# A change to a kernel

A Trainium2 kernel in Tile for eight cores. Each change is traced through the code before it is run; then its result is given, and at the end why.

## The inputs

From the reference program:

~~~python
kernel_name = 'mk_seq_postln_d2_jaxref_r4_bee1ac'
~~~

The reference program's inputs, by name, type and shape, before any split over the cores:

~~~text
L0_attn_x: bfloat16 [4, 1024, 512]
L0_attn_wq: bfloat16 [512, 512]
L0_attn_wk: bfloat16 [512, 512]
L0_attn_wv: bfloat16 [512, 512]
L0_attn_wo: bfloat16 [512, 512]
L0_attn_bo: bfloat16 [512]
L0_ffn_W1: bfloat16 [2048, 512]
L0_ffn_b1: bfloat16 [2048]
L0_ffn_W2: bfloat16 [512, 2048]
L0_ffn_b2: bfloat16 [512]
L1_attn_Wq: bfloat16 [512, 512]
L1_attn_bq: bfloat16 [512]
L1_attn_Wk: bfloat16 [512, 512]
L1_attn_bk: bfloat16 [512]
L1_attn_Wv: bfloat16 [512, 512]
L1_attn_bv: bfloat16 [512]
L1_attn_Wo: bfloat16 [512, 512]
L1_attn_bo: bfloat16 [512]
L1_ffn_W0: bfloat16 [2048, 512]
L1_ffn_bias0: bfloat16 [2048]
L1_ffn_W1: bfloat16 [512, 2048]
L1_ffn_bias1: bfloat16 [512]
~~~

## The kernel

This version passes the check below. Parts that the changes do not touch are left out, as marked.

~~~python
import math
import numpy as np
from concourse import mybir, bass
from concourse.libnrt import get_dma_mask_from_physical, PhysicalAddress, logical_to_physical_core_id
F32 = mybir.dt.float32
BF = mybir.dt.bfloat16
FP16 = mybir.dt.float16
ALU = mybir.AluOpType
AF = mybir.ActivationFunctionType
AX = mybir.AxisListType
GROUPS = [list(range(8))]
ALL8 = ("core_a", "core_b", "hbm")
def input_shard_spec():
    return {
        "L0_attn_x": (("core_a", "core_b"), None, None),
        "L0_attn_wq": (None, "hbm"),
        "L0_attn_wk": (None, "hbm"),
        "L0_attn_wv": (None, "hbm"),
        "L0_ffn_W1": (ALL8, None),
        "L0_ffn_W2": (None, ALL8),
        "L1_attn_Wq": (ALL8, None),
        "L1_attn_Wk": (ALL8, None),
# ... lines 23 to 27 left out
class Peers:
    def __init__(self, tc):
        self.tc = tc
    def arms(self):
        return self.tc.SwitchCoreId([mybir.EngineType.Pool], n=128)
    @staticmethod
    def target(arm, rank):
        d = logical_to_physical_core_id(
            arm.logical - arm.logical % 8 + rank, arm.node_id_4, trn_type="TRN2")
        mask = get_dma_mask_from_physical(int(arm) % 128, d)
        return PhysicalAddress.from_phys(d), mask
    @staticmethod
    def incoming(arm, ranks):
        n = 0
        base = arm.logical - arm.logical % 8
        for r in ranks:
            s = logical_to_physical_core_id(base + r, arm.node_id_4, trn_type="TRN2")
            d = logical_to_physical_core_id(arm.logical, arm.node_id_4, trn_type="TRN2")
            n += bin(get_dma_mask_from_physical(s, d)).count("1")
        return n
def kernel(tc, ins, outs):
    nc = tc.nc
    out = outs[0]
    pid = nc.partition_id()
    half = pid % 2
    PE, ACT, DVE, POOL, SP = nc.tensor, nc.scalar, nc.vector, nc.gpsimd, nc.sync
    SCALE = 1.0 / math.sqrt(32.0)
    MAGIC = 12582912.0
    peers = Peers(tc)
    decay = np.exp(-np.arange(1024, dtype=np.float64) / 1024.0)
    dk = decay.reshape(2, 2, 2, 128).transpose(1, 3, 0, 2).reshape(2, 128, 4)
    dec_dram = nc.inline_tensor(
        np.ascontiguousarray(np.concatenate([dk, 1e-6 / dk], axis=2).astype(np.float32)), name="decay_tab")
    eye = np.eye(128, dtype=np.float32)
    bf = mybir.dt.np(BF)
    eyeb_dram = nc.inline_tensor(eye.astype(bf), name="eyeb_tab")
    cm = np.where(np.arange(128)[:, None] <= np.arange(128)[None, :], 3.0e38, 0.0)
    cm_dram = nc.inline_tensor(np.ascontiguousarray(np.concatenate([cm, cm], axis=1)).astype(bf), name="cmask_tab")
    bm = np.zeros((128, 132), dtype=np.float32)
    for j in range(4):
        bm[j * 32:(j + 1) * 32, j * 32:(j + 1) * 32] = 1.0
        bm[j * 32:(j + 1) * 32, 128 + j] = 1.0
    f32_dram = nc.inline_tensor(np.ascontiguousarray(np.concatenate([eye, bm, bm], axis=1)), name="f32_tab")
    with tc.sbuf_pool(name="const", bufs=1) as cst, \
         tc.sbuf_pool(name="wts", bufs=1) as wp, \
         tc.psum_pool(name="ps", bufs=1) as pp, \
         tc.manual_schedule(engines={mybir.EngineType.PE, mybir.EngineType.Activation, mybir.EngineType.DVE}):
        at_cm = tc.sbuf_pool(name="attn", bufs=1)
        at = at_cm.__enter__()
        def psS(shape, dt, name):
            return pp.tile(shape, dt, tag="s", bufs=2, name=name)
        def psA(shape, dt, name):
            return pp.tile(shape, dt, tag="a", bufs=2, name=name)
        def psM(shape, dt, name):
            return pp.tile(shape, dt, tag="m", bufs=2, name=name)
        xin = at.tile([128, 8, 512], BF, name="xin")
        xd = ins["L0_attn_x"]
        def load_x(eng, t0, n):
            eng.dma_start(out=xin[:, t0:t0 + n, :],
                          in_=xd[0, t0 * 128:(t0 + n) * 128, :].rearrange("(t p) d -> p t d", p=128))
        wq = at.tile([128, 4, 256], BF, name="wq")
        wk = at.tile([128, 4, 256], BF, name="wk")
        wv = at.tile([128, 4, 256], BF, name="wv")
        w1n = at.tile([128, 2, 512], BF, name="w1n")
        w2n = at.tile([128, 4, 256], BF, name="w2n")
        qkn = wp.tile([128, 512], BF, name="qkn")
        von = wp.tile([128, 512], BF, name="von")
        f0n = wp.tile([128, 2, 512], BF, name="f0n")
        f1n = wp.tile([128, 4, 256], BF, name="f1n")
        identb = cst.tile([128, 128], BF, name="identb")
        cmask = cst.tile([128, 2, 128], BF, name="cmask")
        f32t = cst.tile([128, 392], F32, name="f32t")
        identf = f32t[:, 0:128]
        bmask = f32t[:, 128:392].rearrange("p (a b) -> p a b", a=2)
        def load_c(eng, tl, nm):
            eng.dma_start(out=tl[:], in_=ins[nm][:, :].rearrange("(c p) d -> p c d", p=128))
        load_x(SP, 0, 2)
        ACT.dma_start(out=identb[:], in_=eyeb_dram[:, :])
        load_x(ACT, 2, 2)
        load_c(SP, wk, "L0_attn_wk")
        load_c(ACT, wq, "L0_attn_wq")
        load_c(SP, w1n, "L0_ffn_W1")
        load_c(ACT, w2n, "L0_ffn_W2")
        load_c(SP, wv, "L0_attn_wv")
        SP.dma_start(out=f32t[:], in_=f32_dram[:, :])
        SP.dma_start(out=cmask[:].rearrange("p a b -> p (a b)"), in_=cm_dram[:, :])
        load_x(SP, 4, 2)
        load_x(SP, 6, 2)
        SP.dma_start(out=qkn[0:64, :], in_=ins["L1_attn_Wq"][:, :])
        SP.dma_start(out=qkn[64:128, :], in_=ins["L1_attn_Wk"][:, :])
        SP.dma_start(out=von[0:64, :], in_=ins["L1_attn_Wv"][:, :])
        SP.dma_start(out=von[64:128, :], in_=ins["L1_attn_Wo"][:, :])
        load_c(SP, f0n, "L1_ffn_W0")
        load_c(SP, f1n, "L1_ffn_W1")
        bst = cst.tile([36, 128], BF, name="bstage")
        SP.dma_start(out=bst[0:16, :], in_=ins["L0_ffn_b1"][:].rearrange("(c p) -> c p", p=128))
        SP.dma_start(out=bst[16:32, :], in_=ins["L1_ffn_bias0"][:].rearrange("(c p) -> c p", p=128))
        SP.dma_start(out=bst[32:36, :], in_=ins["L1_attn_bq"][:].rearrange("(c p) -> c p", p=128))
        wo = wp.tile([128, 4, 512], BF, name="wo")
        wod = ins["L0_attn_wo"]
        SP.dma_start(out=wo[:, 0:2, :], in_=wod[bass.ds(half * 256, 256), :].rearrange("(c p) d -> p c d", p=128))
        SP.dma_start(out=wo[:, 2:4, :], in_=wod[bass.ds(256 - half * 256, 256), :].rearrange("(c p) d -> p c d", p=128))
        xown = wp.tile([128, 4, 512], BF, name="xown")
        for q in range(2):
            SP.dma_start(out=xown[:, 2 * q:2 * q + 2, :],
                         in_=xd[0, bass.ds(half * 256 + q * 512, 256), :].rearrange("(t p) d -> p t d", p=128))
        brow = cst.tile([1, 5, 512], BF, name="brow")
        for i, nm in enumerate(("L0_attn_bo", "L1_attn_bk", "L1_attn_bv", "L1_attn_bo", "L1_ffn_bias1")):
            SP.dma_start(out=brow[:, i, :], in_=ins[nm][None, :])
        b2bc = cst.tile([128, 512], BF, name="b2bc")
        SP.dma_start(out=b2bc[:], in_=ins["L0_ffn_b2"][:].partition_broadcast(128))
        dtab = cst.tile([128, 8], F32, name="dtab")
        SP.dma_start(out=dtab[:], in_=dec_dram[bass.ds(half, 1), :, :].rearrange("o p c -> (o p) c"))
        ACT.preload_act_table_set("natural_log_exp_and_others")
        ones = cst.tile([128, 512], BF, name="ones")
        DVE.memset(ones[:], 1.0)
        onesf = cst.tile([128, 128], F32, name="onesf")
        DVE.memset(onesf[:], 1.0)
        epsc = cst.tile([128, 3], F32, name="epsc")
        DVE.memset(epsc[:, 0:1], 1e-5)
        DVE.memset(epsc[:, 1:2], MAGIC)
        DVE.memset(epsc[:, 2:3], -0.5)
        def warm(n):
            pw = psA([128, 512], F32, "warm")
            for _ in range(n):
                PE.matmul(pw[:], lhsT=ones[:, 0:128], rhs=ones[:], start=True, stop=True)
        warm(7)
        xT = at.tile([128, 4, 1024], BF, name="xT")
        QT = at.tile([128, 2, 1024], BF, name="QT")
        KT = at.tile([128, 2, 1024], BF, name="KT")
        V = at.tile([128, 8, 256], BF, name="V")
        def make_xT(t, eng):
            pt = psM([128, 4, 128], BF, "xtp")
            for c in range(4):
                PE.transpose(pt[:, c, :], xin[:, t, c * 128:(c + 1) * 128], identb[:])
            eng(xT[:, :, t * 128:(t + 1) * 128], pt[:])
        def proj_T(dst, w, g, hf, eng):
            ps = psM([128, 512], F32, "projT")
            for c in range(4):
                PE.matmul(ps[:], lhsT=w[:, c, g * 128:(g + 1) * 128],
                          rhs=xT[:, c, hf * 512:(hf + 1) * 512], start=(c == 0), stop=(c == 3))
            eng(dst[:, g, hf * 512:(hf + 1) * 512], ps[:])
        def proj_V(t0, eng):
            ps = psM([128, 2, 256], F32, "projV")
            for t in range(2):
                for c in range(4):
                    PE.matmul(ps[:, t, :], lhsT=xT[:, c, (t0 + t) * 128:(t0 + t + 1) * 128],
                              rhs=wv[:, c, :], start=(c == 0), stop=(c == 3))
            eng(V[:, t0:t0 + 2, :], ps[:])
        def gather(dst, src, stream):
            with tc.collective(replica_groups=GROUPS, stream=stream, shared_outs=[dst[:]], sems=1) as cc:
                inc = cc.remote_dma_broadcast_einops(dst[:], src[:], remote_sem=cc.sems[0], repeat="R p f -> S p R f")
                cc.wait_inc(cc.sems[0], inc, acquire=[dst[:]])
        am = cst.tile([128, 2], F32, name="am")
        amx = cst.tile([1, 2], F32, name="amx")
        amg = cst.tile([1, 8, 2], F32, name="amg")
        dl = cst.tile([1, 4], F32, name="dl")
        dlb = cst.tile([128, 4], F32, name="dlb")
        sh1 = wp.tile([128, 2048], BF, name="sh1")
        sh2 = wp.tile([128, 1024], BF, name="sh2")
        sh3 = wp.tile([128, 2048], BF, name="sh3")
        WF = wp.tile([128, 8, 2048], BF, name="WF")
        WA = wp.tile([128, 8, 1024], BF, name="WA")
        WG = wp.tile([128, 8, 2048], BF, name="WG")
        T = [at.tile([128, 1024], BF, name="T%d" % i) for i in range(2)]
        wflat = [w1n[:].rearrange("p a b -> p (a b)"), w2n[:].rearrange("p a b -> p (a b)")]
        cp = cst.tile([128, 4], F32, name="cp")
        cnts = cst.tile([1, 4], F32, name="cnts")
        cng = cst.tile([1, 8, 4], F32, name="cng")
        al = cst.tile([1, 4], F32, name="al")
        aln = cst.tile([1, 2, 2], F32, name="aln")
        alb = cst.tile([128, 4], F32, name="alb")
        bcolf = cst.tile([128, 36], F32, name="bcolf")
        def absmax(i):
            DVE.tensor_reduce(am[:, i:i + 1], wflat[i], axis=AX.X, op=ALU.max, apply_absolute_value=True)
        def absmax_send():
            pam = psM([1, 2, 128], F32, "pam")
            for i in range(2):
                PE.transpose(pam[:, i, :], am[:, i:i + 1], identf)
            DVE.tensor_reduce(amx[:], pam[:], axis=AX.X, op=ALU.max)
            gather(amg, amx, "amax")
        def thresholds():
            DVE.tensor_reduce(dl[:, 0:2], amg[:].rearrange("p r k -> p k r"), axis=AX.X, op=ALU.max)
            DVE.tensor_scalar(dl[:, 2:4], dl[:, 0:2], -0.05, None, op0=ALU.mult)
            DVE.tensor_scalar(dl[:, 0:2], dl[:, 0:2], 0.05, None, op0=ALU.mult)
            pdl = psM([128, 4], F32, "pdl")
            PE.matmul(pdl[:], lhsT=onesf[0:1, :], rhs=dl[:], start=True, stop=True)
            DVE.tensor_copy(dlb[:], pdl[:])
        def ternarize(i):
            A = at.tile([128, 1024], BF, name="mA")
            B = at.tile([128, 1024], BF, name="mB")
            DVE.tensor_scalar(A[:], wflat[i], dlb[:, i:i + 1], None, op0=ALU.is_gt)
            DVE.tensor_scalar(B[:], wflat[i], dlb[:, 2 + i:3 + i], None, op0=ALU.is_lt)
            DVE.tensor_tensor(T[i][:], A[:], B[:], op=ALU.subtract)
        def trans_block(dst_aps, src_aps, eng=None):
            pt = psM([128, len(src_aps), 128], BF, "wtp")
            for j, s in enumerate(src_aps):
                PE.transpose(pt[:, j, :], s, identb[:])
            (eng or DVE.tensor_copy)(dst_aps, pt[:])
        def wf1():
            trans_block(sh1[:, 0:1024].rearrange("p (c k) -> p c k", c=8),
                        [T[0][:, h * 512 + c * 128:h * 512 + (c + 1) * 128] for c in range(4) for h in range(2)])
        def wf2():
            trans_block(sh1[:, 1024:2048].rearrange("p (h k) -> p h k", h=8),
                        [T[1][:, o * 256 + h * 128:o * 256 + (h + 1) * 128] for h in range(2) for o in range(4)])
            gather(WF, sh1, "wf")
        s2 = sh2[:].rearrange("p (c m) -> p c m", c=4)
        def wa1():
            trans_block(s2[:, :, 0:128], [qkn[:, c * 128:(c + 1) * 128] for c in range(4)])
        def wa2():
            trans_block(s2[:, :, 128:256], [von[:, c * 128:(c + 1) * 128] for c in range(4)])
            gather(WA, sh2, "wa")
        def wg():
            trans_block(sh3[:, 0:1024].rearrange("p (c k) -> p c k", c=8),
                        [f0n[:, h, c * 128:(c + 1) * 128] for c in range(4) for h in range(2)], ACT.copy)
            trans_block(sh3[:, 1024:2048].rearrange("p (c k) -> p c k", c=8),
                        [f1n[:, o, h * 128:(h + 1) * 128] for h in range(2) for o in range(4)], ACT.copy)
            gather(WG, sh3, "wg")
        def count(i):
            P = at.tile([128, 1024], BF, name="mP")
            DVE.tensor_tensor_reduce(P[:], T[i][:], wflat[i], 1.0, 0.0, ALU.mult, ALU.add, cp[:, 2 * i:2 * i + 1])
            DVE.tensor_tensor_reduce(P[:], T[i][:], T[i][:], 1.0, 0.0, ALU.mult, ALU.add, cp[:, 2 * i + 1:2 * i + 2])
        def count_send():
            pc = psM([1, 4], F32, "pcnt")
            PE.matmul(pc[:], lhsT=onesf[:, 0:1], rhs=cp[:], start=True, stop=True)
            DVE.tensor_copy(cnts[:], pc[:])
            gather(cng, cnts, "cnt")
        def alphas():
            DVE.tensor_reduce(al[:], cng[:].rearrange("p r k -> p k r"), axis=AX.X, op=ALU.add)
            alv = al[:].rearrange("p (i k) -> p i k", k=2)
            DVE.tensor_scalar(aln[:, :, 1:2], alv[:, :, 1:2], 1.0, None, op0=ALU.max)
            DVE.reciprocal(aln[:, :, 1:2], aln[:, :, 1:2])
            DVE.tensor_tensor(aln[:, :, 0:1], alv[:, :, 0:1], aln[:, :, 1:2], op=ALU.mult)
            pal = psM([128, 4], F32, "pal")
            PE.matmul(pal[:], lhsT=onesf[0:1, :], rhs=aln[:].rearrange("p i k -> p (i k)"), start=True, stop=True)
            DVE.tensor_copy(alb[:], pal[:])
            pbc = psM([128, 36], BF, "pbc")
            PE.transpose(pbc[:], bst[:], identb[0:36, 0:36])
            DVE.tensor_copy(bcolf[:], pbc[:])
        x1 = wp.tile([128, 4, 512], FP16, name="x1")
        x1T = wp.tile([128, 4, 512], FP16, name="x1T")
        lnp = wp
        lnst = {}
        def ln_bn(src, k):
            st6 = lnp.tile([128, 6], F32, name="bst6", bufs=4)
            DVE.bn_stats(st6[:], src)
            mv = lnp.tile([128, 2], F32, name="bmv", bufs=4)
            DVE.bn_aggr(mv[:], st6[:])
            lnst[k] = [mv, lnp.tile([128, 1], F32, name="brs", bufs=4)]
        def ln_rs(k, how):
            mv, rs = lnst[k]
            if how == "lnexp":
                ACT.activation(rs[:], mv[:, 1:2], AF.Ln, bias=epsc[:, 0:1])
                ACT.activation(rs[:], rs[:], AF.Exp, scale=-0.5)
            elif how == "rsqrt":
                ACT.activation(rs[:], mv[:, 1:2], AF.Abs_reciprocal_sqrt, bias=epsc[:, 0:1])
            else:
                POOL.tensor_scalar(rs[:], mv[:, 1:2], 1e-5, None, op0=ALU.add)
                POOL.tensor_tensor(rs[:], rs[:], epsc[:, 2:3], op=ALU.pow)
        def ln_ap(dst, src, k):
            mv, rs = lnst[k]
            DVE.tensor_scalar(dst, src, mv[:, 0:1], rs[:], op0=ALU.subtract, op1=ALU.mult)
        def ln_all(dst, src, k, how):
            ln_bn(src, k)
            ln_rs(k, how)
            ln_ap(dst, src, k)
        def transp(dst, src, ident, dt, t, eng):
            pt = psM([128, 4, 128], dt, "trp")
            for c in range(4):
                PE.transpose(pt[:, c, :], src[:, c * 128:(c + 1) * 128], ident[:])
            eng(dst[:, :, t * 128:(t + 1) * 128], pt[:])
        identh = cst.tile([128, 128], FP16, name="identh")
        ctx = at.tile([128, 2, 2, 512], BF, name="ctx")
        cx = wp.tile([128, 2, 4, 256], BF, name="cx")
        def exchange_ctx(qh):
            with tc.collective(replica_groups=GROUPS, stream="ctx%d" % qh, shared_outs=[cx[:, qh, 2:4, :]], sems=1) as cc:
                for arm in peers.arms():
                    me = arm.logical % 8
                    pa, mask = peers.target(arm, me ^ 1)
                    cc.remote_dma(cx[:, qh, 2:4, :], ctx[:, qh, 1 - me % 2, :], remote_sem=cc.sems[0],
                                  pid=pa.pnc, routing_id=pa.rid, dma_engine_mask=mask)
                    cc.wait_inc(cc.sems[0], peers.incoming(arm, [me ^ 1]), acquire=[cx[:, qh, 2:4, :]])
            DVE.tensor_copy(cx[:, qh, 0:2, :].rearrange("p g w -> p (g w)"),
                            ctx[:, qh, bass.ds(half, 1), :].rearrange("p o w -> p (o w)"))
        wops = {}
        def wo_mm(t):
            q, w = t // 2, t % 2
            ps = wops[t] = psM([128, 512], F32, "wops")
            PE.matmul(ps[:], lhsT=ones[0:1, 0:128], rhs=brow[:, 0, :], start=True, stop=False)
            PE.matmul(ps[:], lhsT=identb[:], rhs=xown[:, t, :], start=False, stop=False)
            for c in range(4):
                PE.matmul(ps[:], lhsT=cx[:, q, c, w * 128:(w + 1) * 128], rhs=wo[:, c, :], start=False, stop=(c == 3))
        steps = [(qh, g, kb) for g in range(2) for qh in range(2) for kb in range(4 * qh + 4)]
        Pt = {}
        def scores(i, hp):
            qh, g, kb = steps[i]
            q0 = max(0, kb - 4 * qh) * 128
            st = psS([128, 2, 512], F32, "st")
            for hh in range(2):
                r = (hp * 2 + hh) * 32
                PE.matmul(st[:, hh, q0:512],
                          lhsT=KT[r:r + 32, g, kb * 128:(kb + 1) * 128],
                          rhs=QT[r:r + 32, g, qh * 512 + q0:(qh + 1) * 512],
                          start=True, stop=True, tile_position=(r, 0))
            P = at.tile([128, 2, 512], BF, name="P", bufs=6)
            ACT.activation(P[:, :, q0:512], st[:, :, q0:512], AF.Exp, scale=SCALE)
            Pt[i, hp] = P
        def causal(i):
            qh, g, kb = steps[i]
            if kb >= 4 * qh:
                q0 = (kb - 4 * qh) * 128
                for hp in range(2):
                    P = Pt[i, hp]
                    DVE.tensor_tensor(P[:, :, q0:q0 + 128], P[:, :, q0:q0 + 128], cmask[:], op=ALU.min)
        cur = {}
        def values(i):
            qh, g, kb = steps[i]
            q0 = max(0, kb - 4 * qh) * 128
            nkb = 4 * (qh + 1)
            if kb == 0:
                cur["acc"], cur["sm"] = psA([128, 512], F32, "acc"), psA([128, 512], F32, "sm")
            acc, sm = cur["acc"], cur["sm"]
            for h in range(4):
                PE.matmul(acc[h * 32:(h + 1) * 32, q0:512],
                          lhsT=V[:, kb, g * 128 + h * 32:g * 128 + (h + 1) * 32],
                          rhs=Pt[i, h // 2][:, h % 2, q0:512],
                          start=(kb == 0), stop=(kb == nkb - 1), tile_position=(0, h * 32))
            for h in range(4):
                PE.matmul(sm[h * 32:(h + 1) * 32, q0:512], lhsT=ones[:, 0:32],
                          rhs=Pt[i, h // 2][:, h % 2, q0:512],
                          start=(kb == 0), stop=(kb == nkb - 1), tile_position=(0, h * 32))
            if kb != nkb - 1:
                return None
            rec = at.tile([128, 512], F32, name="rec", bufs=2)
            ACT.activation(rec[:], sm[:], AF.Ln)
            ACT.activation(rec[:], rec[:], AF.Exp, scale=-1.0)
            src = acc
            if i + 1 < len(steps):
                src = at.tile([128, 512], F32, name="accS", bufs=2)
                DVE.tensor_copy(src[:], acc[:])
            def finish():
                cv = ctx[:, qh, :, :].rearrange("p a b -> p (a b)").rearrange("p (h g w) -> p h g w", h=2, g=2)
                DVE.tensor_tensor(cv[:, :, g, :], src[:].rearrange("p (h w) -> p h w", h=2),
                                  rec[:].rearrange("p (h w) -> p h w", h=2), op=ALU.mult)
            return finish
        dcopy, acopy = DVE.tensor_copy, ACT.copy
        def warmM(n):
            pw = psM([128, 512], F32, "warmM")
            for _ in range(n):
                PE.matmul(pw[:], lhsT=ones[:, 0:128], rhs=ones[:], start=True, stop=True)
        for t in range(4):
            make_xT(t, dcopy if t % 2 else acopy)
        proj_T(KT, wk, 0, 0, acopy)
        proj_T(QT, wq, 0, 0, acopy)
        absmax(0)
        absmax(1)
        fill = {
            0: [lambda: proj_V(0, dcopy)],
            1: [lambda: proj_V(2, dcopy), lambda: make_xT(4, dcopy)],
            2: [absmax_send, lambda: make_xT(5, dcopy), lambda: make_xT(6, dcopy), lambda: make_xT(7, dcopy),
                lambda: proj_T(QT, wq, 0, 1, dcopy)],
            4: [lambda: proj_T(KT, wk, 0, 1, dcopy)],
            5: [lambda: proj_V(4, dcopy)],
            6: [lambda: proj_V(6, dcopy), thresholds],
            7: [lambda: warmM(2), lambda: ternarize(0)],
            8: [lambda: proj_T(KT, wk, 1, 0, dcopy), lambda: ternarize(1)],
            9: [lambda: proj_T(QT, wq, 1, 0, dcopy)],
            10: [wf1, lambda: warmM(1)],
            11: [wf2, lambda: warmM(1)],
            12: [lambda: warmM(2), lambda: count(0)],
            13: [lambda: proj_T(QT, wq, 1, 1, dcopy)],
            14: [lambda: proj_T(KT, wk, 1, 1, dcopy), lambda: dcopy(identh[:], identb[:])],
            15: [lambda: warmM(2), lambda: count(1)],
            16: [lambda: warmM(2), count_send],
            17: [lambda: exchange_ctx(0), wa1, lambda: warmM(1)],
            18: [wa2, lambda: warmM(1)],
            19: [lambda: wo_mm(0), lambda: ln_bn(wops[0][:], 0)],
            20: [lambda: wo_mm(1), lambda: ln_bn(wops[1][:], 1), lambda: ln_rs(0, "lnexp")],
            21: [lambda: warmM(1), lambda: ln_ap(x1[:, 0, :], wops[0][:], 0), lambda: ln_rs(1, "lnexp")],
            22: [lambda: warmM(1), lambda: ln_ap(x1[:, 1, :], wops[1][:], 1),
                 lambda: transp(x1T, x1[:, 0, :], identh, FP16, 0, dcopy)],
            23: [lambda: transp(x1T, x1[:, 1, :], identh, FP16, 1, dcopy), lambda: warmM(1), alphas],
        }
        scores(0, 0)
        scores(0, 1)
        causal(0)
        fin_ = None
        for i in range(len(steps)):
            last = i + 1 == len(steps)
            if not last:
                scores(i + 1, 0)
            for f in fill.get(i, ()):
                f()
            if fin_:
                fin_()
            if not last:
                scores(i + 1, 1)
            fin_ = values(i)
            if not last:
                causal(i + 1)
        fin_()
        exchange_ctx(1)
        at_cm.__exit__(None, None, None)
        lt_cm = tc.sbuf_pool(name="late", bufs=1, reuse_waits="tile")
        wk_ = lt_cm.__enter__()
        def xr(name, dt):
            return wk_.tile([128, 4, 512], dt, name=name)
        def xt(name, dt):
            return wk_.tile([128, 4, 512], dt, name=name, tag="xt", bufs=2)
        WF1 = WF[:, :, 0:1024].rearrange("p r (c h) -> p r c h", c=4)
        WF2 = WF[:, :, 1024:2048].rearrange("p r (h o) -> p r h o", h=2)
        hT = wk_.tile([128, 16, 512], FP16, name="hT")
        def ffn1(xTt, W1v, bias0, scale, hf, r2):
            ps = psS([128, 4, 256], F32, "f1ps")
            for k in range(4):
                for c in range(4):
                    PE.matmul(ps[:, k, :], lhsT=W1v[:, r2 * 2 + k // 2, c, (k % 2) * 128:(k % 2 + 1) * 128],
                              rhs=xTt[:, c, hf * 256:(hf + 1) * 256], start=(c == 0), stop=(c == 3))
            for k in range(4):
                i = r2 * 4 + k
                ACT.activation(hT[:, i, hf * 256:(hf + 1) * 256], ps[:, k, :], AF.Gelu,
                               bias=bcolf[:, bias0 + i:bias0 + i + 1], scale=scale)
        ACT.preload_act_table(AF.Gelu)
        a1 = alb[:, 0:1]
        ffn1(x1T, WF1, 0, a1, 0, 0)
        wo_mm(2)
        ffn1(x1T, WF1, 0, a1, 0, 1)
# ... lines 455 to 464 left out
        y = wk_.tile([128, 4, 512], F32, name="y")
        ym = cst.tile([128, 4], F32, name="ym")
# ... lines 467 to 473 left out
        ym1 = cst.tile([128, 1], F32, name="ym1")
# ... lines 475 to 478 left out
        yx = cst.tile([1, 1], F32, name="yx")
        DVE.tensor_reduce(yx[:], pym[:], axis=AX.X, op=ALU.max)
        yg = cst.tile([1, 8, 1], F32, name="yg")
# ... lines 482 to 484 left out
        def z_x1(t):
            zps[t] = psA([128, 512], F32, "zps")
            PE.matmul(zps[t][:], lhsT=identh[:], rhs=x1[:, t, :], start=True, stop=False)
        def warmS(n):
            pw = psS([128, 512], F32, "warmS")
            for _ in range(n):
                PE.matmul(pw[:], lhsT=ones[:, 0:128], rhs=ones[:], start=True, stop=True)
# ... lines 492 to 497 left out
        ysb = cst.tile([128, 4], F32, name="ysb")
# ... lines 499 to 501 left out
        dhi = cst.tile([128, 128], BF, name="dhi")
        DVE.tensor_scalar(dhi[:], identf, ysb[:, 0:1], None, op0=ALU.mult)
        hib = cst.tile([128, 1], BF, name="hib")
        DVE.tensor_copy(hib[:], ysb[:, 0:1])
        DVE.tensor_tensor(ysb[:, 2:3], ysb[:, 0:1], hib[:], op=ALU.subtract)
        dlo = cst.tile([128, 128], BF, name="dlo")
# ... lines 508 to 510 left out
        Kr = wk_.tile([128, 4, 512], BF, name="Kr")
        Vr = wk_.tile([128, 4, 4, 132], BF, name="Vr")
        POOL.memset(Vr[:, :, :, 128:132], 1.0)
        qts = {}
        def q_act(t):
            yt = y[:, t, :]
            ACT.activation(yt, yt, AF.Identity, bias=epsc[:, 1:2], scale=ysb[:, 1:2])
        def q_dve(t):
            qt = qts[t] = wk_.tile([128, 512], BF, name="qt", bufs=4)
            DVE.tensor_scalar(qt[:], y[:, t, :], MAGIC, 7.0, op0=ALU.subtract, op1=ALU.min)
            DVE.tensor_scalar(qt[:], qt[:], -7.0, None, op0=ALU.max)
        def z_q(t):
            PE.matmul(zps[t][:], lhsT=dhi[:], rhs=qts[t][:], start=False, stop=False)
            PE.matmul(zps[t][:], lhsT=dlo[:], rhs=qts[t][:], start=False, stop=True)
        kvps = {}
        def kv(t, k):
            if k == 0:
                kvps[t] = psS([128, 2, 512], F32, "kvps")
            ps = kvps[t]
            b0, m0 = ((1, 64), (2, 128))[k]
            PE.matmul(ps[:, k, :], lhsT=ones[0:1, 0:128], rhs=brow[:, b0, :], start=True, stop=False)
            for c in range(4):
                PE.matmul(ps[:, k, :], lhsT=x2T[:, c, t * 128:(t + 1) * 128],
                          rhs=WAv[:, :, c, m0:m0 + 64], start=False, stop=(c == 3))
        def k_out(t):
            ACT.activation(Kr[:, t, :], kvps[t][:, 0, :], AF.Relu, scale=dtab[:, t:t + 1])
        def v_out(t):
            DVE.tensor_copy(Vr[:, t, :, 0:128], kvps[t][:, 1, :].rearrange("p (m k) -> p m k", m=4))
        def x2_T(t):
            transp(x2T, x2[:, t, :], identb, BF, t, acopy)
        def bn(t):
            ln_bn(zps[t][:], t)
            ln_rs(t, "rsqrt")
        def ap(t):
            ln_ap(x2[:, t, :], zps[t][:], t)
# ... lines 546 to 586 left out
        QTl = wk_.tile([128, 4, 512], BF, name="QTl")
        def q_proj(m):
            ps = psM([128, 512], F32, "qps")
            for c in range(4):
                for k in range(2):
                    PE.matmul(ps[k * 64:(k + 1) * 64, :], lhsT=WAv[:, 2 * m + k, c, 0:64], rhs=x2T[:, c, :],
                              start=(c == 0), stop=(c == 3), tile_position=(0, k * 64))
            ACT.activation(QTl[:, m, :], ps[:], AF.Relu, bias=bcolf[:, 32 + m:33 + m])
        q_proj(0)
        kvp = wk_.tile([128, 4, 132], F32, name="kvp")
# ... lines 597 to 604 left out
        kvr = wk_.tile([128, 4, 132], F32, name="kvr")
        with tc.collective(replica_groups=GROUPS, stream="kv", shared_outs=[kvr[:]], sems=1) as cc:
            for arm in peers.arms():
                me = arm.logical % 8
                pa, mask = peers.target(arm, me ^ 1)
                cc.remote_dma(kvr[:], kvp[:], remote_sem=cc.sems[0],
                              pid=pa.pnc, routing_id=pa.rid, dma_engine_mask=mask)
                cc.wait_inc(cc.sems[0], peers.incoming(arm, [me ^ 1]), acquire=[kvr[:]])
        for m in range(1, 4):
            q_proj(m)
        warmS(2)
        kvb = wk_.tile([128, 4, 132], BF, name="kvb")
# ... lines 617 to 620 left out
        for tp in range(2):
# ... lines 622 to 629 left out
            rd = wk_.tile([128, 2, 16, 1], F32, name="rd", bufs=2)
# ... lines 631 to 633 left out
            for tt in range(2):
                ao = wk_.tile([128, 16, 32], BF, name="ao", bufs=4)
# ... lines 636 to 639 left out
        def ao_T(t):
            transp(aoT, aos[t][:].rearrange("p h k -> p (h k)"), identb, BF, t, acopy)
        def lwo(t):
            po = pos[t] = psA([128, 512], F32, "lwo")
            PE.matmul(po[:], lhsT=ones[0:1, 0:128], rhs=brow[:, 3, :], start=True, stop=False)
            PE.matmul(po[:], lhsT=identb[:], rhs=x2[:, t, :], start=False, stop=False)
            for c in range(4):
                PE.matmul(po[:], lhsT=aoT[:, c, t * 128:(t + 1) * 128], rhs=WAv[:, :, c, 192:256], start=False, stop=(c == 3))
        def bn3(t, how):
            ln_bn(pos[t][:], t)
            ln_rs(t, how)
        def ap3(t):
            ln_ap(x3[:, t, :], pos[t][:], t)
# ... lines 653 to 685 left out
        for t in range(4):
            ps = psA([128, 512], F32, "g2ps")
            PE.matmul(ps[:], lhsT=ones[0:1, 0:128], rhs=brow[:, 4, :], start=True, stop=False)
            PE.matmul(ps[:], lhsT=identh[:], rhs=x3[:, t, :], start=False, stop=False)
            for i in range(16):
                PE.matmul(ps[:], lhsT=hT[:, i, t * 128:(t + 1) * 128], rhs=WG2[:, i // 2, i % 2, :],
                          start=False, stop=(i == 15))
            ln_all(x4[:, t, :], ps[:], t, "rsqrt")
            ft = fw[:, t, :].rearrange("p (r d) -> p r d", r=8)
            r0 = (t // 2) * 512 + (t % 2) * 128
            with tc.collective(replica_groups=GROUPS, stream="out%d" % t, shared_outs=[fw[:, t, :]], sems=1) as cc:
                for arm in tc.SwitchCoreId([mybir.EngineType.Pool, mybir.EngineType.SP], n=128):
                    me = arm.logical % 8
                    if me:
                        pa, mask = peers.target(arm, 0)
                        cc.remote_dma(ft[:, me, :], x4[:, t, :], remote_sem=cc.sems[0],
                                      pid=pa.pnc, routing_id=pa.rid, dma_engine_mask=mask)
                    else:
                        SP.dma_start(out=out[0, r0:r0 + 128, :], in_=x4[:, t, :])
                        cc.wait_entry_barrier(synchronizes=[fw[:, t, :]])
                        cc.wait_inc(cc.sems[0], peers.incoming(arm, range(1, 8)), acquire=[fw[:, t, :]])
                        SP.dma_start(out=out[1:4, r0:r0 + 128, :].rearrange("b w d -> w b d"), in_=ft[:, 2:8:2, :])
                        SP.dma_start(out=out[0:4, r0 + 256:r0 + 384, :].rearrange("b w d -> w b d"), in_=ft[:, 1:8:2, :])
        lt_cm.__exit__(None, None, None)
~~~

## The check

Each version is built for the chip and then run in the instruction-level simulator with its race detector on. The run must end, and the outputs must be finite and agree with the reference within bounds. A version can fail by a data race, a semaphore race, a deadlock, NaN or inf, wrong values, a read of memory that it has not written, or a refusal by the build. The simulator fills memory that was never written with NaN and refuses most reads of bytes that still belong to an earlier tile. Tile gives a tile its slot at its first write; tiles of one tag take their slots in the order in which the code first writes them, while other ready work may be reordered; a deadlock over slots is found when the kernel is built.

## Change 1, to the kernel above

~~~diff
--- before.py
+++ after.py
@@ -62,7 +62,7 @@
     bf = mybir.dt.np(BF)
     eyeb_dram = nc.inline_tensor(eye.astype(bf), name="eyeb_tab")
     cm = np.where(np.arange(128)[:, None] <= np.arange(128)[None, :], 3.0e38, 0.0)
-    cm_dram = nc.inline_tensor(np.ascontiguousarray(np.concatenate([cm, cm], axis=1)).astype(bf), name="cmask_tab")
+    cm_dram = nc.inline_tensor(cm.astype(bf), name="cmask_tab")
     bm = np.zeros((128, 132), dtype=np.float32)
     for j in range(4):
         bm[j * 32:(j + 1) * 32, j * 32:(j + 1) * 32] = 1.0
@@ -70,16 +70,19 @@
     f32_dram = nc.inline_tensor(np.ascontiguousarray(np.concatenate([eye, bm, bm], axis=1)), name="f32_tab")
     with tc.sbuf_pool(name="const", bufs=1) as cst, \
          tc.sbuf_pool(name="wts", bufs=1) as wp, \
-         tc.psum_pool(name="ps", bufs=1) as pp, \
          tc.manual_schedule(engines={mybir.EngineType.PE, mybir.EngineType.Activation, mybir.EngineType.DVE}):
         at_cm = tc.sbuf_pool(name="attn", bufs=1)
         at = at_cm.__enter__()
+        pool = {}
+        ps_cm = tc.psum_pool(name="ps1", bufs=1)
+        pool["p"] = ps_cm.__enter__()
+        bufs = {"s": 3, "a": 1, "m": 1}
         def psS(shape, dt, name):
-            return pp.tile(shape, dt, tag="s", bufs=2, name=name)
+            return pool["p"].tile(shape, dt, tag="s", bufs=bufs["s"], name=name)
         def psA(shape, dt, name):
-            return pp.tile(shape, dt, tag="a", bufs=2, name=name)
+            return pool["p"].tile(shape, dt, tag="a", bufs=bufs["a"], name=name)
         def psM(shape, dt, name):
-            return pp.tile(shape, dt, tag="m", bufs=2, name=name)
+            return pool["p"].tile(shape, dt, tag="m", bufs=bufs["m"], name=name)
         xin = at.tile([128, 8, 512], BF, name="xin")
         xd = ins["L0_attn_x"]
         def load_x(eng, t0, n):
@@ -95,7 +98,7 @@
         f0n = wp.tile([128, 2, 512], BF, name="f0n")
         f1n = wp.tile([128, 4, 256], BF, name="f1n")
         identb = cst.tile([128, 128], BF, name="identb")
-        cmask = cst.tile([128, 2, 128], BF, name="cmask")
+        cmask = cst.tile([128, 128], BF, name="cmask")
         f32t = cst.tile([128, 392], F32, name="f32t")
         identf = f32t[:, 0:128]
         bmask = f32t[:, 128:392].rearrange("p (a b) -> p a b", a=2)
@@ -103,14 +106,14 @@
             eng.dma_start(out=tl[:], in_=ins[nm][:, :].rearrange("(c p) d -> p c d", p=128))
         load_x(SP, 0, 2)
         ACT.dma_start(out=identb[:], in_=eyeb_dram[:, :])
-        load_x(ACT, 2, 2)
-        load_c(SP, wk, "L0_attn_wk")
-        load_c(ACT, wq, "L0_attn_wq")
-        load_c(SP, w1n, "L0_ffn_W1")
+        load_c(ACT, wk, "L0_attn_wk")
+        load_c(SP, wq, "L0_attn_wq")
+        load_c(ACT, w1n, "L0_ffn_W1")
+        load_x(SP, 2, 2)
         load_c(ACT, w2n, "L0_ffn_W2")
         load_c(SP, wv, "L0_attn_wv")
+        SP.dma_start(out=cmask[:], in_=cm_dram[:, :])
         SP.dma_start(out=f32t[:], in_=f32_dram[:, :])
-        SP.dma_start(out=cmask[:].rearrange("p a b -> p (a b)"), in_=cm_dram[:, :])
         load_x(SP, 4, 2)
         load_x(SP, 6, 2)
         SP.dma_start(out=qkn[0:64, :], in_=ins["L1_attn_Wq"][:, :])
@@ -141,6 +144,8 @@
         ACT.preload_act_table_set("natural_log_exp_and_others")
         ones = cst.tile([128, 512], BF, name="ones")
         DVE.memset(ones[:], 1.0)
+        zeros = cst.tile([1, 32], BF, name="zeros")
+        DVE.memset(zeros[:], 0.0)
         onesf = cst.tile([128, 128], F32, name="onesf")
         DVE.memset(onesf[:], 1.0)
         epsc = cst.tile([128, 3], F32, name="epsc")
@@ -153,27 +158,28 @@
                 PE.matmul(pw[:], lhsT=ones[:, 0:128], rhs=ones[:], start=True, stop=True)
         warm(7)
         xT = at.tile([128, 4, 1024], BF, name="xT")
-        QT = at.tile([128, 2, 1024], BF, name="QT")
-        KT = at.tile([128, 2, 1024], BF, name="KT")
+        KQ = at.tile([128, 2, 2, 1024], BF, name="KQ")
         V = at.tile([128, 8, 256], BF, name="V")
-        def make_xT(t, eng):
-            pt = psM([128, 4, 128], BF, "xtp")
-            for c in range(4):
-                PE.transpose(pt[:, c, :], xin[:, t, c * 128:(c + 1) * 128], identb[:])
-            eng(xT[:, :, t * 128:(t + 1) * 128], pt[:])
-        def proj_T(dst, w, g, hf, eng):
-            ps = psM([128, 512], F32, "projT")
-            for c in range(4):
-                PE.matmul(ps[:], lhsT=w[:, c, g * 128:(g + 1) * 128],
-                          rhs=xT[:, c, hf * 512:(hf + 1) * 512], start=(c == 0), stop=(c == 3))
-            eng(dst[:, g, hf * 512:(hf + 1) * 512], ps[:])
-        def proj_V(t0, eng):
+        def make_xT(ch, eng):
+            pt = psM([128, 4, 2, 128], BF, "xtp")
+            for t in range(2):
+                for c in range(4):
+                    PE.transpose(pt[:, c, t, :], xin[:, 2 * ch + t, c * 128:(c + 1) * 128], identb[:])
+            eng(xT[:, :, ch * 256:(ch + 1) * 256], pt[:].rearrange("p c t w -> p c (t w)"))
+        def proj_KQ(g, ch, eng):
+            ps = psM([128, 2, 256], F32, "projT")
+            for k, w in ((0, wk), (1, wq)):
+                for c in range(4):
+                    PE.matmul(ps[:, k, :], lhsT=w[:, c, g * 128:(g + 1) * 128],
+                              rhs=xT[:, c, ch * 256:(ch + 1) * 256], start=(c == 0), stop=(c == 3))
+            eng(KQ[:, g, :, ch * 256:(ch + 1) * 256], ps[:])
+        def proj_V(ch, eng):
             ps = psM([128, 2, 256], F32, "projV")
             for t in range(2):
                 for c in range(4):
-                    PE.matmul(ps[:, t, :], lhsT=xT[:, c, (t0 + t) * 128:(t0 + t + 1) * 128],
+                    PE.matmul(ps[:, t, :], lhsT=xT[:, c, (2 * ch + t) * 128:(2 * ch + t + 1) * 128],
                               rhs=wv[:, c, :], start=(c == 0), stop=(c == 3))
-            eng(V[:, t0:t0 + 2, :], ps[:])
+            eng(V[:, 2 * ch:2 * ch + 2, :], ps[:])
         def gather(dst, src, stream):
             with tc.collective(replica_groups=GROUPS, stream=stream, shared_outs=[dst[:]], sems=1) as cc:
                 inc = cc.remote_dma_broadcast_einops(dst[:], src[:], remote_sem=cc.sems[0], repeat="R p f -> S p R f")
@@ -297,18 +303,18 @@
                 PE.transpose(pt[:, c, :], src[:, c * 128:(c + 1) * 128], ident[:])
             eng(dst[:, :, t * 128:(t + 1) * 128], pt[:])
         identh = cst.tile([128, 128], FP16, name="identh")
-        ctx = at.tile([128, 2, 2, 512], BF, name="ctx")
+        ctx = at.tile([128, 4, 2, 256], BF, name="ctx")
         cx = wp.tile([128, 2, 4, 256], BF, name="cx")
         def exchange_ctx(qh):
             with tc.collective(replica_groups=GROUPS, stream="ctx%d" % qh, shared_outs=[cx[:, qh, 2:4, :]], sems=1) as cc:
                 for arm in peers.arms():
                     me = arm.logical % 8
                     pa, mask = peers.target(arm, me ^ 1)
-                    cc.remote_dma(cx[:, qh, 2:4, :], ctx[:, qh, 1 - me % 2, :], remote_sem=cc.sems[0],
+                    cc.remote_dma(cx[:, qh, 2:4, :], ctx[:, 2 * qh + 1 - me % 2, :, :], remote_sem=cc.sems[0],
                                   pid=pa.pnc, routing_id=pa.rid, dma_engine_mask=mask)
                     cc.wait_inc(cc.sems[0], peers.incoming(arm, [me ^ 1]), acquire=[cx[:, qh, 2:4, :]])
             DVE.tensor_copy(cx[:, qh, 0:2, :].rearrange("p g w -> p (g w)"),
-                            ctx[:, qh, bass.ds(half, 1), :].rearrange("p o w -> p (o w)"))
+                            ctx[:, bass.ds(half + 2 * qh, 1), :, :].rearrange("p o g w -> p (o g w)"))
         wops = {}
         def wo_mm(t):
             q, w = t // 2, t % 2
@@ -317,117 +323,127 @@
             PE.matmul(ps[:], lhsT=identb[:], rhs=xown[:, t, :], start=False, stop=False)
             for c in range(4):
                 PE.matmul(ps[:], lhsT=cx[:, q, c, w * 128:(w + 1) * 128], rhs=wo[:, c, :], start=False, stop=(c == 3))
-        steps = [(qh, g, kb) for g in range(2) for qh in range(2) for kb in range(4 * qh + 4)]
+        def wo_out(t):
+            z = at.tile([128, 512], F32, name="zS", bufs=2)
+            DVE.tensor_copy(z[:], wops[t][:])
+            wops[t] = z
+            ln_bn(z[:], t)
+        steps = [(g, qc, kp) for g in range(2) for qc in range(4) for kp in range(qc + 1)]
         Pt = {}
-        def scores(i, hp):
-            qh, g, kb = steps[i]
-            q0 = max(0, kb - 4 * qh) * 128
-            st = psS([128, 2, 512], F32, "st")
-            for hh in range(2):
-                r = (hp * 2 + hh) * 32
-                PE.matmul(st[:, hh, q0:512],
-                          lhsT=KT[r:r + 32, g, kb * 128:(kb + 1) * 128],
-                          rhs=QT[r:r + 32, g, qh * 512 + q0:(qh + 1) * 512],
-                          start=True, stop=True, tile_position=(r, 0))
-            P = at.tile([128, 2, 512], BF, name="P", bufs=6)
-            ACT.activation(P[:, :, q0:512], st[:, :, q0:512], AF.Exp, scale=SCALE)
-            Pt[i, hp] = P
+        def scores(i):
+            g, qc, kp = steps[i]
+            diag = kp == qc
+            wid = 384 if diag else 512
+            for hp in range(2):
+                st = psS([128, 2, 512], F32, "st")
+                for k in range(2):
+                    off = 128 if diag and k else 0
+                    for hh in range(2):
+                        r = (hp * 2 + hh) * 32
+                        PE.matmul(st[:, hh, k * 256:k * 256 + 256 - off],
+                                  lhsT=KQ[r:r + 32, g, 0, (2 * kp + k) * 128:(2 * kp + k + 1) * 128],
+                                  rhs=KQ[r:r + 32, g, 1, qc * 256 + off:(qc + 1) * 256],
+                                  start=True, stop=True, tile_position=(r, 0))
+                P = at.tile([128, 2, 512], BF, name="P", bufs=6)
+                ACT.activation(P[:, :, 0:wid], st[:, :, 0:wid], AF.Exp, scale=SCALE)
+                Pt[i, hp] = P
         def causal(i):
-            qh, g, kb = steps[i]
-            if kb >= 4 * qh:
-                q0 = (kb - 4 * qh) * 128
+            g, qc, kp = steps[i]
+            if kp == qc:
                 for hp in range(2):
-                    P = Pt[i, hp]
-                    DVE.tensor_tensor(P[:, :, q0:q0 + 128], P[:, :, q0:q0 + 128], cmask[:], op=ALU.min)
+                    Pv = Pt[i, hp][:].rearrange("p h (k w) -> p h k w", k=2)[:, :, :, 0:128]
+                    DVE.tensor_tensor(Pv, Pv, cmask[:, None, None, :].to_broadcast([128, 2, 2, 128]), op=ALU.min)
         cur = {}
         def values(i):
-            qh, g, kb = steps[i]
-            q0 = max(0, kb - 4 * qh) * 128
-            nkb = 4 * (qh + 1)
-            if kb == 0:
-                cur["acc"], cur["sm"] = psA([128, 512], F32, "acc"), psA([128, 512], F32, "sm")
-            acc, sm = cur["acc"], cur["sm"]
-            for h in range(4):
-                PE.matmul(acc[h * 32:(h + 1) * 32, q0:512],
-                          lhsT=V[:, kb, g * 128 + h * 32:g * 128 + (h + 1) * 32],
-                          rhs=Pt[i, h // 2][:, h % 2, q0:512],
-                          start=(kb == 0), stop=(kb == nkb - 1), tile_position=(0, h * 32))
-            for h in range(4):
-                PE.matmul(sm[h * 32:(h + 1) * 32, q0:512], lhsT=ones[:, 0:32],
-                          rhs=Pt[i, h // 2][:, h % 2, q0:512],
-                          start=(kb == 0), stop=(kb == nkb - 1), tile_position=(0, h * 32))
-            if kb != nkb - 1:
+            g, qc, kp = steps[i]
+            diag = kp == qc
+            if kp == 0:
+                cur["acc"] = psA([128, 2, 256], F32, "acc")
+                for h in range(4):
+                    PE.matmul(cur["acc"][h * 32:(h + 1) * 32].rearrange("p a b -> p (a b)"), lhsT=zeros[0:1, :],
+                              rhs=ones[0:1, :], start=True, stop=False, tile_position=(0, h * 32))
+            acc = cur["acc"]
+            for w in range(2):
+                for k in range(2):
+                    off = 128 if diag and k else 0
+                    for h in range(4):
+                        PE.matmul(acc[h * 32:(h + 1) * 32, w, off:256],
+                                  lhsT=ones[:, 0:32] if w else V[:, 2 * kp + k, g * 128 + h * 32:g * 128 + (h + 1) * 32],
+                                  rhs=Pt[i, h // 2][:, h % 2, k * 256:k * 256 + 256 - off],
+                                  start=False, stop=(diag and k == 1 and w == 1), tile_position=(0, h * 32))
+            if not diag:
                 return None
-            rec = at.tile([128, 512], F32, name="rec", bufs=2)
-            ACT.activation(rec[:], sm[:], AF.Ln)
-            ACT.activation(rec[:], rec[:], AF.Exp, scale=-1.0)
             src = acc
             if i + 1 < len(steps):
-                src = at.tile([128, 512], F32, name="accS", bufs=2)
+                src = at.tile([128, 2, 256], F32, name="accS", bufs=2)
                 DVE.tensor_copy(src[:], acc[:])
+            rec = at.tile([128, 256], F32, name="rec", bufs=2)
+            ACT.activation(rec[:], src[:, 1, :], AF.Ln)
+            ACT.activation(rec[:], rec[:], AF.Exp, scale=-1.0)
             def finish():
-                cv = ctx[:, qh, :, :].rearrange("p a b -> p (a b)").rearrange("p (h g w) -> p h g w", h=2, g=2)
-                DVE.tensor_tensor(cv[:, :, g, :], src[:].rearrange("p (h w) -> p h w", h=2),
-                                  rec[:].rearrange("p (h w) -> p h w", h=2), op=ALU.mult)
+                DVE.tensor_tensor(ctx[:, qc, g, :], src[:, 0, :], rec[:], op=ALU.mult)
             return finish
         dcopy, acopy = DVE.tensor_copy, ACT.copy
         def warmM(n):
             pw = psM([128, 512], F32, "warmM")
             for _ in range(n):
                 PE.matmul(pw[:], lhsT=ones[:, 0:128], rhs=ones[:], start=True, stop=True)
-        for t in range(4):
-            make_xT(t, dcopy if t % 2 else acopy)
-        proj_T(KT, wk, 0, 0, acopy)
-        proj_T(QT, wq, 0, 0, acopy)
-        absmax(0)
-        absmax(1)
+        pre = {
+            0: [lambda: proj_V(0, dcopy), lambda: make_xT(1, acopy), lambda: proj_KQ(0, 1, dcopy)],
+            2: [lambda: make_xT(2, dcopy), lambda: proj_KQ(0, 2, dcopy)],
+            5: [lambda: proj_KQ(0, 3, dcopy)],
+        }
         fill = {
-            0: [lambda: proj_V(0, dcopy)],
-            1: [lambda: proj_V(2, dcopy), lambda: make_xT(4, dcopy)],
-            2: [absmax_send, lambda: make_xT(5, dcopy), lambda: make_xT(6, dcopy), lambda: make_xT(7, dcopy),
-                lambda: proj_T(QT, wq, 0, 1, dcopy)],
-            4: [lambda: proj_T(KT, wk, 0, 1, dcopy)],
-            5: [lambda: proj_V(4, dcopy)],
-            6: [lambda: proj_V(6, dcopy), thresholds],
-            7: [lambda: warmM(2), lambda: ternarize(0)],
-            8: [lambda: proj_T(KT, wk, 1, 0, dcopy), lambda: ternarize(1)],
-            9: [lambda: proj_T(QT, wq, 1, 0, dcopy)],
-            10: [wf1, lambda: warmM(1)],
-            11: [wf2, lambda: warmM(1)],
-            12: [lambda: warmM(2), lambda: count(0)],
-            13: [lambda: proj_T(QT, wq, 1, 1, dcopy)],
-            14: [lambda: proj_T(KT, wk, 1, 1, dcopy), lambda: dcopy(identh[:], identb[:])],
-            15: [lambda: warmM(2), lambda: count(1)],
-            16: [lambda: warmM(2), count_send],
-            17: [lambda: exchange_ctx(0), wa1, lambda: warmM(1)],
-            18: [wa2, lambda: warmM(1)],
-            19: [lambda: wo_mm(0), lambda: ln_bn(wops[0][:], 0)],
-            20: [lambda: wo_mm(1), lambda: ln_bn(wops[1][:], 1), lambda: ln_rs(0, "lnexp")],
-            21: [lambda: warmM(1), lambda: ln_ap(x1[:, 0, :], wops[0][:], 0), lambda: ln_rs(1, "lnexp")],
-            22: [lambda: warmM(1), lambda: ln_ap(x1[:, 1, :], wops[1][:], 1),
-                 lambda: transp(x1T, x1[:, 0, :], identh, FP16, 0, dcopy)],
-            23: [lambda: transp(x1T, x1[:, 1, :], identh, FP16, 1, dcopy), lambda: warmM(1), alphas],
+            0: [lambda: absmax(0)],
+            1: [lambda: proj_V(1, dcopy), lambda: absmax(1)],
+            2: [absmax_send],
+            3: [lambda: proj_V(2, dcopy)],
+            4: [lambda: make_xT(3, dcopy), thresholds],
+            5: [lambda: ternarize(0)],
+            6: [lambda: proj_V(3, dcopy), lambda: ternarize(1)],
+            7: [wf1, lambda: warmM(1)],
+            8: [wf2, lambda: warmM(1)],
+            9: [lambda: proj_KQ(1, 0, dcopy)],
+            10: [lambda: proj_KQ(1, 1, dcopy), lambda: count(0)],
+            11: [lambda: warmM(1), lambda: count(1)],
+            12: [lambda: proj_KQ(1, 2, dcopy), count_send],
+            13: [lambda: dcopy(identh[:], identb[:]), lambda: warmM(1)],
+            14: [lambda: exchange_ctx(0), lambda: proj_KQ(1, 3, dcopy)],
+            15: [wa1, lambda: warmM(1)],
+            16: [wa2, lambda: warmM(1)],
+            17: [lambda: wo_mm(0), lambda: wo_out(0)],
+            18: [lambda: ln_rs(0, "lnexp"), lambda: wo_mm(1), lambda: wo_out(1), lambda: ln_ap(x1[:, 0, :], wops[0][:], 0)],
+            19: [lambda: ln_rs(1, "lnexp"), lambda: transp(x1T, x1[:, 0, :], identh, FP16, 0, dcopy),
+                 lambda: ln_ap(x1[:, 1, :], wops[1][:], 1)],
         }
-        scores(0, 0)
-        scores(0, 1)
+        pre[9] = fill.pop(9)
+        make_xT(0, acopy)
+        proj_KQ(0, 0, acopy)
+        scores(0)
         causal(0)
         fin_ = None
         for i in range(len(steps)):
             last = i + 1 == len(steps)
+            for f in pre.get(i, ()):
+                f()
             if not last:
-                scores(i + 1, 0)
+                scores(i + 1)
             for f in fill.get(i, ()):
                 f()
             if fin_:
                 fin_()
-            if not last:
-                scores(i + 1, 1)
             fin_ = values(i)
             if not last:
                 causal(i + 1)
         fin_()
         exchange_ctx(1)
+        transp(x1T, x1[:, 1, :], identh, FP16, 1, dcopy)
+        alphas()
         at_cm.__exit__(None, None, None)
+        ps_cm.__exit__(None, None, None)
+        ps_cm = tc.psum_pool(name="ps2", bufs=1, reuse_waits="tile")
+        pool["p"] = ps_cm.__enter__()
+        bufs.update({"s": 2, "a": 2, "m": 2})
         lt_cm = tc.sbuf_pool(name="late", bufs=1, reuse_waits="tile")
         wk_ = lt_cm.__enter__()
         def xr(name, dt):
@@ -707,3 +723,4 @@
                         SP.dma_start(out=out[1:4, r0:r0 + 128, :].rearrange("b w d -> w b d"), in_=ft[:, 2:8:2, :])
                         SP.dma_start(out=out[0:4, r0 + 256:r0 + 384, :].rearrange("b w d -> w b d"), in_=ft[:, 1:8:2, :])
         lt_cm.__exit__(None, None, None)
+        ps_cm.__exit__(None, None, None)
~~~

### Trace

1. The diff, hunk by hunk.
 - `cm_dram` becomes one [128, 128] table, and `cmask` becomes [128, 128].
 - The PSUM pool `pp` is replaced by `pool["p"]`: "ps1" with s/a/m bufs 3/1/1, later "ps2" with 2/2/2 and `reuse_waits="tile"`.
 - The load order on SP and ACT changes.
 - `zeros` [1, 32] is added.
 - `QT` and `KT` merge into `KQ` [128, 2, 2, 1024], indexed (g, K or Q, token).
 - `make_xT`, `proj_KQ` and `proj_V` now work in chunks of 256 tokens.
 - `ctx` becomes [128, 4, 2, 256], and both readers in `exchange_ctx` follow.
 - `wo_out` is added and evacuates to `zS`.
 - `steps` becomes (g, qc, kp); `scores`, `causal` and `values` are rewritten.
 - `pre` is added, `fill` is rewritten, and `pre[9] = fill.pop(9)`.
 - The second x1 transpose and `alphas` move after `exchange_ctx(1)`; the pools are swapped and closed.

2. Do the PSUM banks fit? `st` is 2×512×4 = 4096 bytes, or two banks. Three slots take 6, one "a" takes 1 and one "m" takes 1, so 8 of 8. `xtp` is 4×2×128×2 = 2048 bytes; `projT` and `projV` are 2×256×4 = 2048 bytes. Each fits its one bank. In "ps2" the sum is 4+2+2 = 8. This closes by count.

3. Is the mask right? On a diagonal step, k=0 fills columns 0..255 with queries 0..255 of the chunk, and k=1 fills 256..383 with queries 128..255. The view `(k w)` with `[:, :, :, 0:128]` picks columns 0..127 and 256..383, which are the two blocks where the key block equals the query block. A [128,128] mask repeated over h and k fits. `wid = 384` covers exactly what was written to PSUM. No fault.

4. Do the `st` matmuls of different row tiles share a bank? For hp=0, hh=0 uses rows 0..31 and columns `st[:, 0, ...]`, one bank; hh=1 uses rows 32..63 and the other bank. The two k matmuls in one bank have the same row tile. Each has `start=True`, and the second clears bits only; the Trainium skill states that `first_mm` clears bits and not data, so the k=0 result stays. Closed.

5. The accumulator. `acc` holds values in w=0 and sums in w=1, in one bank. If each group began with its own `start=True`, one would clear the other's bits. The code instead issues, per quadrant h, one `start=True` matmul of `zeros` by `ones` over all 512 columns. That writes zeros and sets the bits; every later matmul has `start=False` and adds, as the skill's PSUM page describes. Operands are [1, 32] and [1, 512], K=1, written by DVE memsets before the loop. The zone is sound.

6. Slot "a" with one buffer: the next `acc` is first written at the next kp=0, after `DVE.tensor_copy(src[:], acc[:])` of the earlier one. `rec` reads `src[:, 1, :]`, the copy. On the last step `src` is `acc` itself and nothing follows in "a" within ps1. No cycle here.

7. `ctx`: exchange 0 reads chunks 0 and 1, both g. With the step list formed by hand, g=0 has 1+2+3+4 = 10 steps:
 0 (0,0,0); 1,2 (qc=1); 3,4,5 (qc=2); 6..9 (qc=3);
 10 (1,0,0); 11,12 (1,1,·); 13,14,15 (1,2,·); 16..19 (1,3,·).
 Step 12 ends qc=1 for g=1, and its finish runs in trip 13 by `if fin_: fin_()`. `exchange_ctx(0)` is in fill 14, later. Chunk index `half + 2 * qh` matches the sent `2 * qh + 1 - me % 2`. Good.

8. `V`: `proj_V(1)` in fill 1 precedes `values(2)`, the first kp=1. `proj_V(2)` in fill 3 precedes `values(5)`; `proj_V(3)` in fill 6 precedes `values(9)`. The fills run before `values(i)` in each trip. All writes come first.

9. `KQ`: is each chunk written before `scores` reads it? A trip runs `pre[i]`, then `scores(i + 1)`, then `fill[i]`.
 - Before the loop: `proj_KQ(0, 0)` then `scores(0)`.
 - Trip 0: pre has `proj_KQ(0, 1)`; then `scores(1)`, qc=1. Written.
 - Trip 2: pre has `proj_KQ(0, 2)`; then `scores(3)`, qc=2. Written.
 - Trip 5: pre has `proj_KQ(0, 3)`, whose xT came in fill 4; then `scores(6)`. Written.
 - Trip 9: `pre[9]` holds `proj_KQ(1, 0)`; then `scores(10)` = (1,0,0). Written.
 - Trip 10: `pre.get(10)` is empty. `scores(11)` = (1,1,0) reads `rhs=KQ[r:r + 32, 1, 1, 256:512]`. Its only writer is `proj_KQ(1, 1, dcopy)`, which stands in `fill[10]`, after it.
 
10. Could anything else write those bytes? `eng(KQ[:, g, :, ch * 256:(ch + 1) * 256], ps[:])` is the only write to `KQ`, with g=1, ch=1 only in that fill entry. `KQ` is a single tile in `at` with one slot, first written for g=0, so the slot exists and no allocation fault stops the read. Could scheduling move the producer ahead? PE and DVE are under `manual_schedule`, and dependencies follow code order: the later write would be a write-after-read against the matmul, so it waits. The read therefore meets bytes nobody wrote, on every schedule.

11. The same happens again: trip 12 runs `scores(13)` = (1,2,0), reading g=1 query columns 512..767, before `proj_KQ(1, 2, dcopy)` in `fill[12]`. Chunk 3 is safe: fill 14 precedes `scores(16)` in trip 15. Only entry 9 was moved to `pre`; entries 10 and 12 were left behind.

12. What the read yields: step 11 is off the diagonal, so its `st` is whole and the NaN would pass through Exp into P and then into `acc`. The step is not conditional on core id, so all cores meet it.

13. The rest, briefly. `wo_out` copies `wops` to `zS` before `ln_bn`, and `ln_ap` later reads `wops[t]`, rebound to that copy; two slots serve t=0 and 1. The transpose of x1 row 1 comes after its `ln_ap` in fill 19. `alphas` runs after `count_send`. `identh` is written in fill 13, before the fill 19 transpose. What follows in the late pool is partly left out.

14. Weighing: the banks, accumulator and exchange hold. The certain fault is the matmul of `scores(11)` reading the g=1, chunk 1 queries of `KQ` before any write. Its first sign should be the read of never-written memory; the same fault could instead be reported as NaN on the way, since the fill is NaN. The forecast is a failure by unwritten read.

Verdict before the run: it reads memory that it has not written, or goes out of bounds (chance of passing: 3 in 100).

### Result

The version read memory that it had not written, or went out of bounds.

~~~text
concourse.bass_interp.WorkerFailure: Worker process crashed during simulation: 1 (exit code 1), 2 (exit code 1), 3 (exit code 1), 4 (exit code 1), 5 (exit code 1), 6 (exit code 1), 7 (exit code 1), 8 (exit code 1)
Worker 1 raised RuntimeError: Attempt to read data for sbuf tensor KQ_186 (id: 30) accessed memory that's uninitialized
(The other workers' errors are in this exception's `raised`, and on stderr.)
~~~

## Trying a fix

Step 10 already found it: the uninitialized sbuf tensor `KQ_186` is `KQ`, which `scores(11)` reads before `proj_KQ(1, 1, dcopy)` writes that chunk, on all eight workers. Step 11's repeat with `proj_KQ(1, 2, dcopy)` needs the same cure: both belong in `pre`.

~~~diff
--- before.py
+++ after.py
@@ -405,7 +405,7 @@
             8: [wf2, lambda: warmM(1)],
             9: [lambda: proj_KQ(1, 0, dcopy)],
-            10: [lambda: proj_KQ(1, 1, dcopy), lambda: count(0)],
+            10: [lambda: count(0)],
             11: [lambda: warmM(1), lambda: count(1)],
-            12: [lambda: proj_KQ(1, 2, dcopy), count_send],
+            12: [count_send],
             13: [lambda: dcopy(identh[:], identb[:]), lambda: warmM(1)],
             14: [lambda: exchange_ctx(0), lambda: proj_KQ(1, 3, dcopy)],
@@ -418,4 +418,6 @@
         }
         pre[9] = fill.pop(9)
+        pre[10] = [lambda: proj_KQ(1, 1, dcopy)]
+        pre[12] = [lambda: proj_KQ(1, 2, dcopy)]
         make_xT(0, acopy)
         proj_KQ(0, 0, acopy)
~~~

With the two projections in `pre`, chunk 1 is written before `scores(11)` and chunk 2 before `scores(13)`; chunk 3 in fill 14 still precedes `scores(16)`. No tile is added, and each `projT` is emptied before the next "m" tile, so the single slot cannot deadlock. The remaining risk is a later fault hidden by the crash, in the pool swap or the left-out late code. The printed attention path otherwise closes, so a pass is likely. Chance of passing: 88 in 100.

The patched version passed the check.

The pass confirms both moves together; neither was run alone, and the patched version was not run on a chip. The patch cures the order and writes no wait by hand; Tile now makes the moved projections' readers wait for the copy into `KQ`. It gives up the place of two projections between `scores(i + 1)` and `values(i)`: PE now takes them before those scores. "on all eight workers" rests on the code; the printed message gives the read for worker 1 only. Chunk 3 needs no move.

## Why change 1 failed

The deciding rule, from the check's text, is that a read needs an earlier write, and here code order fixes which comes first. Before the change, the g=1 projections in fills 8, 9, 13 and 14 all stood at least one trip before the `scores` calls that first read them, in trip 11 for fills 8 and 9, trip 15 for fill 13 and trip 19 for fill 14. By the code a chip would be harmed too: the queries would be whatever lay in those SBUF bytes, giving wrong scores (not run).

The trace in hindsight. The forecast was right, and by the right cause. Steps 9 and 10 decided it, by running each trip in the order `pre`, `scores(i + 1)`, `fill`. The second fault, in step 11 for chunk 2, is real by the code but was masked in the run; the patched version has neither. Its pass also agrees with steps 2 to 8 on banks, mask, accumulator, slots and `ctx` in the simulator, which settles nothing for the chip. Step 12, on NaN, was not met because the read was refused. Step 13 noted that late-pool lines were left out; the finding did not rest on them.

To carry over. When producers are moved between per-trip lists in a software-pipelined loop, list for every chunk the trip and position of its write against its first read, including the read that runs one step ahead, and check each chunk rather than only the first.
